# A change to a kernel

A Trainium2 kernel in Tile for eight cores. Each change is traced through the code before it is run; then its result is given, and at the end why.

## The inputs

From the reference program:

~~~python
kernel_name = 'mk_recurrent_d1_jaxref_r8_8102f9'
~~~

The reference program's inputs, by name, type and shape, before any split over the cores:

~~~text
L0_attn_x: bfloat16 [8, 1024, 128]
L0_attn_W_qk: bfloat16 [128, 1024]
L0_attn_b_qk: bfloat16 [1024]
L0_attn_W_v: bfloat16 [128, 512]
L0_attn_b_v: bfloat16 [512]
L0_attn_W_out: bfloat16 [512, 128]
L0_attn_b_out: bfloat16 [128]
L0_attn_ln_gamma: bfloat16 [128]
L0_attn_ln_beta: bfloat16 [128]
L0_ffn_Wg: bfloat16 [8, 128]
L0_ffn_W1: bfloat16 [8, 256, 128]
L0_ffn_b1: bfloat16 [8, 256]
L0_ffn_W2: bfloat16 [8, 256, 128]
L0_ffn_b2: bfloat16 [8, 256]
L0_ffn_W3: bfloat16 [8, 128, 256]
L0_ffn_b3: bfloat16 [8, 128]
~~~

## The kernel

This version passes the check below.

~~~python
from concourse import mybir
import concourse.bass as bass
BF = mybir.dt.bfloat16
F32 = mybir.dt.float32
U32 = mybir.dt.uint32
I32 = mybir.dt.int32
AF = mybir.ActivationFunctionType
ALU = mybir.AluOpType
AX = mybir.AxisListType
P = 128
NT = 8
H = 8
NE = 8
CAP = 384
NSLOT = NE * CAP
EPS = 1e-5
SHIFT = 40.0
RS2 = 2 ** -0.5
BURST = 30
def input_shard_spec():
    return {"L0_attn_x": (("core_a", "core_b", "hbm"), None, None)}
def kernel(tc, ins, outs):
    with tc.manual_schedule():
        body(tc, ins, outs)
def body(tc, ins, outs):
    nc = tc.nc
    out = outs[0]
    x = ins["L0_attn_x"]
    V, A, G, T, SP = nc.vector, nc.scalar, nc.gpsimd, nc.tensor, nc.sync
    with tc.sbuf_pool(name="c", bufs=1) as c, tc.sbuf_pool(name="w", bufs=2) as w, \
            tc.tile_pool(name="dr", bufs=1, space=bass.MemoryType.DRAM) as dr, \
            tc.psum_pool(name="ps_s", bufs=2) as ps_s, tc.psum_pool(name="ps_o", bufs=1) as ps_o, \
            tc.psum_pool(name="ps_m", bufs=2) as ps_m:
        def mt(shape, dt, name):
            return ps_m.tile(shape, dt, name=name, tag="m")
        x_sb = c.tile([P, NT, P], BF, name="x_sb")
        xv = x[0, :, :].rearrange("(p t) d -> p t d", p=P)
        SP.dma_start(out=x_sb[:, 0:4, :], in_=xv[:, 0:4, :])
        SP.dma_start(out=x_sb[:, 4:8, :], in_=xv[:, 4:8, :])
        wqk = c.tile([P, 1024], BF, name="wqk")
        SP.dma_start(out=wqk[:], in_=ins["L0_attn_W_qk"][:, :])
        wg_n = c.tile([NE, P], BF, name="wg_n")
        SP.dma_start(out=wg_n[:], in_=ins["L0_ffn_Wg"][:, :])
        bqk = c.tile([4, 256], BF, name="bqk")
        SP.dma_start(out=bqk[:], in_=ins["L0_attn_b_qk"][:].rearrange("(c f) -> c f", c=4))
        wv = c.tile([P, 512], BF, name="wv")
        SP.dma_start(out=wv[:], in_=ins["L0_attn_W_v"][:, :])
        A.preload_act_table(AF.Sqrt)
        ident = c.tile([P, P], BF, name="ident")
        G.memset(ident[:], 0.0)
        G.affine_select(out=ident[:], in_=ident[:], pattern=[[-1, P]], compare_op=ALU.not_equal,
                        fill=1.0, base=0, channel_multiplier=1)
        zer = c.tile([P, 3 * P], BF, name="zer")
        V.memset(zer[:], 0.0)
        epst = c.tile([P, 1], F32, name="epst")
        V.memset(epst[:], EPS)
        xg_d = dr.tile([NSLOT, P], BF, name="xg_d")
        eo_d = dr.tile([NSLOT, P], BF, name="eo_d")
        SP.dma_start(out=xg_d[:, :].rearrange("(p a r) h -> p a (r h)", p=P, a=8),
                     in_=zer[:].unsqueeze(1).to_broadcast([P, 8, 3 * P]))
        w1n = c.tile([P, NE, 2, P], BF, name="w1n")
        SP.dma_start(out=w1n[:], in_=ins["L0_ffn_W1"][:, :, :].rearrange("e (p c) h -> p e c h", c=2))
        w2n = c.tile([P, NE, 2, P], BF, name="w2n")
        SP.dma_start(out=w2n[:], in_=ins["L0_ffn_W2"][:, :, :].rearrange("e (p c) h -> p e c h", c=2))
        b1n = c.tile([NE, 256], BF, name="b1n")
        SP.dma_start(out=b1n[:], in_=ins["L0_ffn_b1"][:, :])
        b2n = c.tile([NE, 256], BF, name="b2n")
        SP.dma_start(out=b2n[:], in_=ins["L0_ffn_b2"][:, :])
        wo = c.tile([P, 4, P], BF, name="wo")
        SP.dma_start(out=wo[:], in_=ins["L0_attn_W_out"][:, :].rearrange("(c p) h -> p c h", p=P))
        w3n = c.tile([P, NE, 256], BF, name="w3n")
        SP.dma_start(out=w3n[:], in_=ins["L0_ffn_W3"][:, :, :].rearrange("e h f -> h e f"))
        bvn = c.tile([4, P], BF, name="bvn")
        SP.dma_start(out=bvn[:], in_=ins["L0_attn_b_v"][:].rearrange("(c f) -> c f", c=4))
        bo = c.tile([1, P], BF, name="bo")
        SP.dma_start(out=bo[:], in_=ins["L0_attn_b_out"][:].rearrange("(o h) -> o h", o=1))
        bet = c.tile([P, P], BF, name="bet")
        SP.dma_start(out=bet[:], in_=ins["L0_attn_ln_beta"][:].rearrange("(o h) -> o h", o=1).broadcast_to([P, P]))
        b3b = c.tile([P, NE * P], BF, name="b3b")
        SP.dma_start(out=b3b[:], in_=ins["L0_ffn_b3"][:, :].rearrange("(o e) h -> o (e h)", o=1).broadcast_to([P, NE * P]))
        gam = c.tile([P, P], BF, name="gam")
        SP.dma_start(out=gam[:], in_=ins["L0_attn_ln_gamma"][:].rearrange("(o h) -> o h", o=1).broadcast_to([P, P]))
        iotaE = c.tile([P, NT, NE], F32, name="iotaE")
        G.iota(iotaE[:], pattern=[[0, NT], [1, NE]], base=0, channel_multiplier=0, allow_small_or_imprecise_dtypes=True)
        eC = c.tile([P, NT, NE], F32, name="eC")
        G.iota(eC[:], pattern=[[0, NT], [CAP, NE]], base=0, channel_multiplier=0, allow_small_or_imprecise_dtypes=True)
        onesP = c.tile([P, P], BF, name="onesP")
        G.memset(onesP[:], 1.0)
        lst = c.tile([P, P], BF, name="lst")
        G.affine_select(out=lst[:], in_=onesP[:], pattern=[[1, P]], compare_op=ALU.is_gt,
                        fill=0.0, base=0, channel_multiplier=-1)
        ones = onesP[0:1, :]
        def rsqrt(y, v, n, iters=2):
            i1 = w.tile([P, n], I32, name="i1")
            V.tensor_scalar(out=i1[:], in0=v[:].bitcast(I32), scalar1=1, scalar2=None, op0=ALU.logical_shift_right)
            V.tensor_scalar(out=y.bitcast(I32), in0=i1[:], scalar1=-1.0, scalar2=1597463007.0, op0=ALU.mult, op1=ALU.add)
            a = w.tile([P, n], F32, name="nwa")
            for _ in range(iters):
                V.tensor_tensor(out=a[:], in0=y, in1=v[:], op=ALU.mult)
                V.scalar_tensor_tensor(out=a[:], in0=a[:], scalar=-0.5, in1=y, op0=ALU.mult, op1=ALU.mult)
                V.scalar_tensor_tensor(out=y, in0=a[:], scalar=1.5, in1=y, op0=ALU.add, op1=ALU.mult)
        st = c.tile([P, NT, 3], F32, name="st")
        rstd = c.tile([P, NT], F32, name="rstd")
        xn = c.tile([P, NT, P], BF, name="xn")
        xnT = c.tile([P, NT * P], BF, name="xnT")
        xT = c.tile([P, NT * P], BF, name="xT")
        def stats(pr):
            V.bn_stats(out=st[:, 2 * pr:2 * pr + 2, :].rearrange("p a b -> p (a b)"),
                       in_=x_sb[:, 2 * pr:2 * pr + 2, :].rearrange("p t d -> p d t"))
        sd = c.tile([P, NT], F32, name="sd")
        def sdev(hf):
            sl = slice(4 * hf, 4 * hf + 4)
            A.activation(out=sd[:, sl], in_=st[:, sl, 2], func=AF.Sqrt, bias=epst[:], scale=1.0 / P)
        def recip(hf):
            sl = slice(4 * hf, 4 * hf + 4)
            V.reciprocal(out=rstd[:, sl], in_=sd[:, sl])
        def warm(n, cols=384):
            ps = ps_s.tile([P, 2, 512], F32, name="s", tag="s")
            for _ in range(n):
                T.matmul(ps[:, 0, 0:cols], zer[:, 0:P], zer[:, 0:cols], start=True, stop=True)
        def norm_x(eng, t):
            eng.tensor_scalar(out=xn[:, t, :], in0=x_sb[:, t, :], scalar1=st[:, t, 1:2], scalar2=rstd[:, t:t + 1],
                              op0=ALU.subtract, op1=ALU.mult)
        def trans(dst, srcs, name, evict):
            n = len(srcs)
            tp = mt([P, 512], BF, name)
            for i, s in enumerate(srcs):
                T.transpose(tp[:, i * P:(i + 1) * P], s, ident[:])
            if evict == "a":
                A.activation(out=dst, in_=tp[:, 0:n * P], func=AF.Copy)
            else:
                V.tensor_copy(out=dst, in_=tp[:, 0:n * P])
        qT = [c.tile([P, 1024], BF, name=f"qT{i}") for i in range(4)]
        kT = [c.tile([P, 1024], BF, name=f"kT{i}") for i in range(4)]
        vA = c.tile([P, NT, H, 65], BF, name="vA")
        wqk_v = wqk[:].rearrange("p (c f j) -> p c f j", c=4, j=2)
        bqf = c.tile([P, 2, 4], F32, name="bqf")
        def proj(i, j, hf, eng="v"):
            ps = mt([P, 512], F32, "pj")
            T.matmul(ps[:], wqk_v[:, i, :, j], xnT[:, hf * 512:(hf + 1) * 512], start=True, stop=True)
            dst = (qT if j == 0 else kT)[i][:, hf * 512:(hf + 1) * 512]
            if eng == "a":
                A.activation(out=dst, in_=ps[:], func=AF.Identity, bias=bqf[:, j, i:i + 1], scale=1.0)
            else:
                V.tensor_scalar(out=dst, in0=ps[:], scalar1=bqf[:, j, i:i + 1], scalar2=None, op0=ALU.add)
        def proj_v(t):
            ps = mt([P, 512], F32, "pv_")
            T.matmul(ps[:], xnT[:, t * P:(t + 1) * P], wv[:], start=True, stop=True)
            V.tensor_copy(out=vA[:, t, :, 0:64], in_=ps[:].rearrange("p (h d) -> p h d", h=H))
        units = []
        blks = []
        for i in range(4):
            for (t0, nt) in ([(0, 4), (4, 4)] if i < 3 else [(0, 4), (4, 2), (6, 1), (7, 1)]):
                kpu = 4 // nt
                b = len(blks)
                blks.append((i, t0, nt, len(units), 8 // kpu))
                for u in range(8 // kpu):
                    units.append((i, t0, nt, [u * kpu + k for k in range(kpu)], b, u))
        NU = len(units)
        s_tiles, p_tiles = {}, {}
        def S(u):
            i, t0, nt, kts, b, _ = units[u]
            Q = nt * P
            s = ps_s.tile([P, 2, 512], F32, name="s", tag="s")
            for k, kt in enumerate(kts):
                for a in range(2):
                    T.matmul(s[:, a, k * Q:(k + 1) * Q], kT[i][a * 64:(a + 1) * 64, kt * P:(kt + 1) * P],
                             qT[i][a * 64:(a + 1) * 64, t0 * P:(t0 + nt) * P], start=True, stop=True)
            s_tiles[u] = s
        def E(u):
            pt = w.tile([P, 2, 512], BF, name="pt", tag="pt", bufs=14)
            A.activation(out=pt[:], in_=s_tiles.pop(u)[:], func=AF.Exp, scale=0.125, bias=-SHIFT)
            p_tiles[u] = pt
        o_tiles = {}
        oT = [c.tile([P, 1024], BF, name=f"oT{i}") for i in range(4)]
        rcall = c.tile([P, 2, 4, NT], F32, name="rcall")
        def PV(u):
            i, t0, nt, kts, b, k0 = units[u]
            Q = nt * P
            if b not in o_tiles:
                if b == len(blks) - 1:
                    o_tiles[b] = ps_s.tile([P, 2, 512], F32, name="s", tag="s")
                else:
                    o_tiles[b] = ps_o.tile([P, 2, 512], F32, name="o", tag="o")
            o = o_tiles[b]
            one = nt <= 2
            pt = p_tiles.pop(u)
            for k, kt in enumerate(kts):
                for a in range(2):
                    for j in range(nt):
                        off = ((a * nt + j) if one else j) * 65
                        T.matmul(o[:, 0 if one else a, off:off + 65], pt[:, a, k * Q + j * P:k * Q + (j + 1) * P],
                                 vA[:, kt, 2 * i + a, :], start=(kt == 0 and j == 0 and (a == 0 or not one)), stop=(kt == NT - 1 and j == nt - 1 and (a == 1 or not one)))
        on_t = {}
        def onorm(b):
            i, t0, nt, _, _ = blks[b]
            o = o_tiles.pop(b)
            if nt <= 2:
                ov = o[:, 0, 0:2 * nt * 65].rearrange("p (a j d) -> p a j d", a=2, j=nt)
            else:
                ov = o[:, :, 0:nt * 65].rearrange("p a (j d) -> p a j d", j=nt)
            on = w.tile([P, nt, 2, 64], BF, name="on", tag="on")
            rc = rcall[:, :, i, t0:t0 + nt]
            V.reciprocal(out=rc, in_=ov[:, :, :, 64])
            V.tensor_tensor(out=on[:].rearrange("p j a d -> p a j d"), in0=ov[:, :, :, 0:64],
                            in1=rc.unsqueeze(3).to_broadcast([P, 2, nt, 64]), op=ALU.mult)
            on_t[b] = on
        def otrans(b):
            i, t0, nt, _, _ = blks[b]
            on = on_t.pop(b)
            trans(oT[i][:, t0 * P:(t0 + nt) * P], [on[:, j, :, :].rearrange("p a d -> p (a d)") for j in range(nt)], "tpo", "v")
        wgT = c.tile([P, 2 * NE], BF, name="wgT")
        slot = c.tile([P, 2, NT], U32, name="slot")
        w12 = c.tile([P, 2, NT], F32, name="w12")
        posm = c.tile([P, NT, NE], F32, name="posm")
        gt = {}
        def g_wg(part):
            if part == 0:
                gt["sm"] = c.tile([NE, 1], F32, name="wgs")
                V.tensor_reduce(out=gt["sm"][:], in_=wg_n[:], op=ALU.add, axis=AX.X)
            elif part == 1:
                gt["nm"] = c.tile([NE, 1], F32, name="wgm")
                V.tensor_scalar(out=gt["nm"][:], in0=gt["sm"][:], scalar1=1.0 / P, scalar2=None, op0=ALU.mult)
            else:
                nm = gt["nm"]
                hl = c.tile([NE, 2, P], BF, name="wghl")
                V.tensor_scalar(out=hl[:, 0, :], in0=wg_n[:], scalar1=nm[:], scalar2=None, op0=ALU.subtract)
                V.scalar_tensor_tensor(out=hl[:, 1, :], in0=wg_n[:], scalar=nm[:], in1=hl[:, 0, :], op0=ALU.subtract, op1=ALU.subtract)
                gt["hl"] = hl
        def biasT():
            tp = mt([P, 512], BF, "tpg")
            bv = bqk[:].rearrange("c (f j) -> c f j", j=2)
            for j in range(2):
                T.transpose(tp[:, 4 * j:4 * j + 4], bv[:, :, j], ident[0:4, 0:4])
            V.tensor_copy(out=bqf[:], in_=tp[:, 0:8].rearrange("p (j c) -> p j c", j=2))
        def g_wgT():
            tp = mt([P, 512], BF, "tpg")
            for j in range(2):
                T.transpose(tp[:, 8 * j:8 + 8 * j], gt["hl"][:, j, :], ident[0:8, 0:8])
            V.tensor_copy(out=wgT[:], in_=tp[:, 0:16])
        def g_logits():
            lp = mt([P, NT, 2 * NE], F32, "lp")
            for t in range(NT):
                T.matmul(lp[:, t, :], xT[:, t * P:(t + 1) * P], wgT[:], start=True, stop=True)
            lo = c.tile([P, NT, NE], F32, name="lo")
            lg = c.tile([P, NT, NE], F32, name="lg")
            V.tensor_copy(out=lo[:], in_=lp[:, :, NE:2 * NE])
            V.tensor_tensor(out=lg[:], in0=lp[:, :, 0:NE], in1=lo[:], op=ALU.add)
            gt["lg"] = lg
        def g_top():
            lg = gt["lg"]
            m8 = c.tile([P, NT, 8], F32, name="m8")
            i8 = c.tile([P, NT, 8], U32, name="i8")
            for t in range(NT):
                V.max(out=m8[:, t, :], in_=lg[:, t, :])
            for t in range(NT):
                V.max_index(out=i8[:, t, :], in_max=m8[:, t, :], in_values=lg[:, t, :])
            gt["m8"] = m8
            idf = c.tile([P, NT, 2], F32, name="idf")
            V.tensor_copy(out=idf[:], in_=i8[:, :, 0:2])
            mk = [c.tile([P, NT, NE], BF, name=f"mk{k}") for k in range(2)]
            for k in range(2):
                V.tensor_tensor(out=mk[k][:], in0=iotaE[:], in1=idf[:, :, k:k + 1].to_broadcast([P, NT, NE]), op=ALU.is_equal)
            M = c.tile([P, NT, NE], BF, name="M")
            V.tensor_tensor(out=M[:], in0=mk[0][:], in1=mk[1][:], op=ALU.add)
            gt["mk"], gt["M"] = mk, M
        def g_pos():
            M = gt["M"]
            pp = mt([P, NT, NE], F32, "pp")
            T.matmul(pp[:, :, :], lst[:], M[:, :, :], start=True, stop=False)
            for dd in range(1, NT):
                T.matmul(pp[:, dd:NT, :], onesP[:], M[:, 0:NT - dd, :], start=False, stop=(dd == NT - 1))
            V.tensor_tensor(out=posm[:], in0=pp[:], in1=M[:], op=ALU.mult)
            posC = c.tile([P, NT, NE], F32, name="posC")
            V.tensor_tensor(out=posC[:], in0=posm[:], in1=eC[:], op=ALU.add)
            slf = c.tile([P, 2, NT], F32, name="slf")
            for k in range(2):
                ms = c.tile([P, NT, NE], F32, name=f"ms{k}")
                V.tensor_tensor(out=ms[:], in0=posC[:], in1=gt["mk"][k][:], op=ALU.mult)
                V.tensor_reduce(out=slf[:, k, :], in_=ms[:], op=ALU.add, axis=AX.X)
            V.tensor_copy(out=slot[:], in_=slf[:])
        scat = []
        def g_scatter():
            for t in range(NT):
                for k in range(2):
                    ins_ = G.indirect_dma_start(out=xg_d[:, :], out_offset=bass.IndirectOffsetOnAxis(ap=slot[:, k, t:t + 1], axis=0),
                                                in_=xn[:, t, :], in_offset=None, oob_is_err=False)
                    if scat:
                        tc.declare_no_dep(ins_.ins, group="scat", reason="scatters write disjoint rows")
                    ins_ = ins_.ins
                    tc.add_to_no_dep_group("scat", ins_)
                    scat.append(ins_)
        def g_weights():
            d = c.tile([P, NT], F32, name="d")
            th = c.tile([P, NT], F32, name="thw")
            V.tensor_tensor(out=d[:], in0=gt["m8"][:, :, 0], in1=gt["m8"][:, :, 1], op=ALU.subtract)
            V.tensor_tensor(out=d[:], in0=d[:], in1=rstd[:], op=ALU.mult)
            A.activation(out=th[:], in_=d[:], func=AF.Tanh, scale=0.5)
            for k in range(2):
                V.tensor_scalar(out=w12[:, k, :], in0=th[:], scalar1=0.5 - k, scalar2=0.5, op0=ALU.mult, op1=ALU.add)
        w1T = c.tile([P, 16, P], BF, name="w1T")
        w2T = c.tile([P, 16, P], BF, name="w2T")
        w3T = c.tile([P, 16, P], BF, name="w3T")
        bT = c.tile([P, 2, 2, NE], F32, name="bT")
        cst = c.tile([1, P], BF, name="cst")
        w3v = w3n[:].rearrange("h e (p c) -> h e c p", c=2)
        xg = c.tile([P, NE, 3, P], BF, name="xg")
        xgT = c.tile([P, NE, CAP], BF, name="xgT")
        sg, hTs = {}, {}
        def wtrans(which, k):
            dst = (w1T, w2T, w3T)[which]
            srcs = []
            for i in range(4):
                e, fc = divmod(k * 4 + i, 2)
                srcs.append(w3v[:, e, fc, :] if which == 2 else (w1n, w2n)[which][:, e, fc, :])
            trans(dst[:, k * 4:(k + 1) * 4, :].rearrange("p a b -> p (a b)"), srcs, "tpw", "v")
        def consts():
            tp = mt([P, 512], BF, "tpc")
            for k, bn in enumerate((b1n, b2n)):
                bv = bn[:].rearrange("e (f c) -> e f c", c=2)
                for cc in range(2):
                    o = (k * 2 + cc) * 8
                    T.transpose(tp[:, o:o + 8], bv[:, :, cc], ident[0:8, 0:8])
            T.transpose(tp[:, 32:36], bvn[:], ident[0:4, 0:4])
            V.tensor_copy(out=bT[:].rearrange("p k c e -> p (k c e)"), in_=tp[:, 0:32])
            bvb = c.tile([P, 4], BF, name="bvb")
            V.tensor_copy(out=bvb[:], in_=tp[:, 32:36])
            gt["bvb"] = bvb
        def consts2():
            cp = mt([1, P], F32, "cp")
            for i in range(4):
                T.matmul(cp[:], gt["bvb"][:, i:i + 1], wo[:, i, :], start=(i == 0), stop=False)
            T.matmul(cp[:], onesP[0:1, 0:1], bo[:], start=False, stop=True)
            V.tensor_copy(out=cst[:], in_=cp[:])
        def xload():
            for q in range(4):
                ld = SP.dma_start(out=xg[:, 2 * q:2 * q + 2, :, :],
                                  in_=xg_d[2 * q * CAP:(2 * q + 2) * CAP, :].rearrange("(e j p) h -> p e j h", p=P, j=3))
                for si in scat:
                    tc.add_manual_dep(ld.ins, si.name,
                                      mybir.DependencyInfo(mybir.DependencyClass.Sync, mybir.DependencyReason.DATA), reason="all scattered rows")
        def xtrans(e):
            trans(xgT[:, e, :], [xg[:, e, j, :] for j in range(3)], "tpx", "v")
        def silu(e):
            g = ps_s.tile([P, 2, 512], F32, name="s", tag="s")
            sg[e] = w.tile([P, 2, CAP], BF, name="sg", tag="sg", bufs=8)
            for fc in range(2):
                T.matmul(g[:, fc, 0:CAP], w1T[:, 2 * e + fc, :], xgT[:, e, :], start=True, stop=True)
            for fc in range(2):
                A.activation(out=sg[e][:, fc, :], in_=g[:, fc, 0:CAP], func=AF.Silu, bias=bT[:, 0, fc, e:e + 1], scale=1.0)
        def vmul(n):
            e, fc = divmod(n, 2)
            if fc == 0:
                hTs[e] = w.tile([P, 2, CAP], BF, name="hT", tag="hT", bufs=8)
            v = mt([P, CAP], F32, "v")
            T.matmul(v[:], w2T[:, n, :], xgT[:, e, :], start=True, stop=True)
            V.scalar_tensor_tensor(out=hTs[e][:, fc, :], in0=v[:], scalar=bT[:, 1, fc, e:e + 1], in1=sg[e][:, fc, :], op0=ALU.add, op1=ALU.mult)
        def eout(e):
            eo = mt([P, 3, P], F32, "eo")
            for j in range(3):
                for fc in range(2):
                    T.matmul(eo[:, j, :], hTs[e][:, fc, j * P:(j + 1) * P], w3T[:, e * 2 + fc, :], start=(fc == 0), stop=(fc == 1))
            eos = w.tile([P, 3, P], BF, name="eos", tag="eos", bufs=3)
            V.tensor_tensor(out=eos[:], in0=eo[:], in1=b3b[:, e * P:(e + 1) * P].unsqueeze(1).to_broadcast([P, 3, P]), op=ALU.add)
            SP.dma_start(out=eo_d[e * CAP:(e + 1) * CAP, :].rearrange("(j p) h -> p j h", p=P), in_=eos[:])
        G2 = c.tile([P, NT, P], F32, name="G2")
        U2 = c.tile([P, NT, P], F32, name="U2")
        bx = c.tile([P, NT, P], F32, name="bx")
        eg = c.tile([P, NT, 2, P], BF, name="eg")
        mo = c.tile([P, NT, P], F32, name="mo")
        def gather():
            for t in range(NT):
                for k in range(2):
                    G.indirect_dma_start(out=eg[:, t, k, :], out_offset=None, in_=eo_d[:, :],
                                         in_offset=bass.IndirectOffsetOnAxis(ap=slot[:, k, t:t + 1], axis=0), oob_is_err=False)
        def comb(t):
            tm = w.tile([P, P], F32, name="tm", tag="tm")
            V.tensor_scalar(out=tm[:], in0=eg[:, t, 0, :], scalar1=w12[:, 0, t:t + 1], scalar2=None, op0=ALU.mult)
            V.scalar_tensor_tensor(out=mo[:, t, :], in0=eg[:, t, 1, :], scalar=w12[:, 1, t:t + 1], in1=tm[:], op0=ALU.mult, op1=ALU.add)
        def gz(t0, nt, eng):
            sl = slice(t0, t0 + nt)
            th = w.tile([P, 4, P], F32, name="th", tag="th")
            z = w.tile([P, 4, P], F32, name="z", tag="z")
            A.activation(out=th[:, 0:nt, :], in_=mo[:, sl, :], func=AF.Tanh, scale=0.5)
            eng.tensor_scalar(out=th[:, 0:nt, :], in0=th[:, 0:nt, :], scalar1=0.5 * RS2, scalar2=0.5 * RS2, op0=ALU.mult, op1=ALU.add)
            eng.tensor_tensor(out=z[:, 0:nt, :], in0=th[:, 0:nt, :], in1=mo[:, sl, :], op=ALU.mult)
            eng.tensor_tensor(out=U2[:, sl, :], in0=z[:, 0:nt, :], in1=bx[:, sl, :], op=ALU.mult)
            V.tensor_tensor(out=G2[:, sl, :], in0=z[:, 0:nt, :], in1=gam[:].unsqueeze(1).to_broadcast([P, nt, P]), op=ALU.mult)
            eng.tensor_tensor(out=U2[:, sl, :], in0=U2[:, sl, :], in1=x_sb[:, sl, :], op=ALU.add)
        y_t = {}
        def ymm(t0, nt, pairs, last):
            if t0 not in y_t:
                y_t[t0] = mt([P, nt, P], F32, "y")
            y = y_t[t0]
            for j in range(nt):
                sl = slice((t0 + j) * P, (t0 + j + 1) * P)
                if 0 in pairs:
                    T.matmul(y[:, j, :], ones, cst[:], start=True, stop=False)
                for i in pairs:
                    T.matmul(y[:, j, :], oT[i][:, sl], wo[:, i, :], start=False, stop=(i == 3))
        def oln(t0, nt):
            y = y_t[t0]
            st2 = c.tile([P, nt, 3], F32, name=f"st2_{t0}")
            rs2 = c.tile([P, nt], F32, name=f"rs2_{t0}")
            ve = c.tile([P, nt], F32, name=f"ve2_{t0}")
            if nt == 1:
                s6 = c.tile([P, 6], F32, name=f"s6_{t0}")
                V.bn_stats(out=s6[:], in_=y[:, 0, :])
                V.bn_aggr(out=st2[:, 0, 1:3], in_=s6[:])
                V.tensor_scalar(out=ve[:], in0=st2[:, :, 2], scalar1=EPS, scalar2=None, op0=ALU.add)
            else:
                for j in range(0, nt, 2):
                    V.bn_stats(out=st2[:, j:j + 2, :].rearrange("p a b -> p (a b)"), in_=y[:, j:j + 2, :].rearrange("p t d -> p d t"))
                V.tensor_scalar(out=ve[:], in0=st2[:, :, 2], scalar1=1.0 / P, scalar2=EPS, op0=ALU.mult, op1=ALU.add)
            rsqrt(rs2[:], ve, nt)
            gt["o", t0] = (st2, rs2)
        def ofin(t0, nt):
            y = y_t.pop(t0)
            st2, rs2 = gt["o", t0]
            res = c.tile([P, nt, P], BF, name=f"res{t0}")
            for j in range(nt):
                tmp = w.tile([P, P], F32, name="tmp", tag="tmp")
                V.scalar_tensor_tensor(out=tmp[:], in0=y[:, j, :], scalar=st2[:, j, 1:2], in1=G2[:, t0 + j, :], op0=ALU.subtract, op1=ALU.mult)
                V.scalar_tensor_tensor(out=res[:, j, :], in0=tmp[:], scalar=rs2[:, j:j + 1], in1=U2[:, t0 + j, :], op0=ALU.mult, op1=ALU.add)
            every = c.tile([P, 8, nt * P], BF, name=f"every{t0}")
            with tc.collective(replica_groups=[list(range(8))], shared_outs=[every[:]], sems=1) as cc:
                (recv,) = cc.sems
                inc = cc.remote_dma_broadcast_einops(every[:], res[:].rearrange("p a b -> p (a b)"), remote_sem=recv, repeat="R p f -> S p R f")
                cc.wait_inc(recv, inc, acquire=[every[:]])
            gt["e", t0] = every
        def ostore(t0, nt):
            SP.dma_start(out=out[:, :, :].rearrange("r (p t) h -> p r (t h)", p=P)[:, :, t0 * P:(t0 + nt) * P], in_=gt["e", t0][:])
        xs = [x_sb[:, t, :] for t in range(NT)]
        xns = [xn[:, t, :] for t in range(NT)]
        warm(4)
        raw = ps_o.tile([P, 2, 1024], BF, name="o", tag="o")
        for t in range(4):
            T.transpose(raw[:, 0, t * P:(t + 1) * P], xs[t], ident[:])
        stats(0)
        stats(1)
        sdev(0)
        A.activation(out=xT[:, 0:512], in_=raw[:, 0, 0:512], func=AF.Copy)
        for t in range(4, 8):
            T.transpose(raw[:, 1, (t - 4) * P:(t - 3) * P], xs[t], ident[:])
        warm(2, 256)
        stats(2)
        recip(0)
        stats(3)
        sdev(1)
        A.preload_act_table(AF.Exp)
        A.activation(out=xT[:, 512:1024], in_=raw[:, 1, 0:512], func=AF.Copy)
        norm_x(G, 3)
        for t in range(3):
            norm_x(V, t)
        recip(1)
        norm_x(G, 7)
        tpn = mt([P, 512], BF, "tpn")
        for t in range(3):
            T.transpose(tpn[:, t * P:(t + 1) * P], xns[t], ident[:])
        biasT()
        T.transpose(tpn[:, 3 * P:4 * P], xns[3], ident[:])
        norm_x(V, 4)
        V.tensor_copy(out=xnT[:, 0:512], in_=tpn[:])
        warm(1, 256)
        norm_x(V, 5)
        norm_x(V, 6)
        g_wg(0)
        kp = mt([P, 512], F32, "pj")
        T.matmul(kp[:, 0:P], wqk_v[:, 0, :, 1], xnT[:, 0:P], start=True, stop=True)
        qp = mt([P, 512], F32, "pj")
        T.matmul(qp[:], wqk_v[:, 0, :, 0], xnT[:, 0:512], start=True, stop=True)
        A.activation(out=kT[0][:, 0:P], in_=kp[:, 0:P], func=AF.Identity, bias=bqf[:, 1, 0:1], scale=1.0)
        V.tensor_scalar(out=qT[0][:, 0:256], in0=qp[:, 0:256], scalar1=bqf[:, 0, 0:1], scalar2=None, op0=ALU.add)
        A.activation(out=qT[0][:, 256:512], in_=qp[:, 256:512], func=AF.Identity, bias=bqf[:, 0, 0:1], scale=1.0)
        g_wg(1)
        tpn = mt([P, 512], BF, "tpn")
        for t in range(4, 8):
            T.transpose(tpn[:, (t - 4) * P:(t - 3) * P], xns[t], ident[:])
        kr = mt([P, 384], F32, "pj")
        T.matmul(kr[:], wqk_v[:, 0, :, 1], xnT[:, P:512], start=True, stop=True)
        S(0)
        V.tensor_scalar(out=kT[0][:, P:512], in0=kr[:], scalar1=bqf[:, 1, 0:1], scalar2=None, op0=ALU.add)
        V.tensor_copy(out=xnT[:, 512:1024], in_=tpn[:])
        G.memset(vA[:, :, :, 64:65], 1.0)
        F = {}
        def at(u, *fs):
            F.setdefault(u, []).extend(fs)
        at(0, lambda: g_wg(2), lambda: proj(0, 1, 1))
        at(1, g_wgT, lambda: proj_v(0))
        at(2, g_logits)
        at(3, lambda: proj_v(1), g_top)
        at(4, lambda: proj_v(2))
        at(5, g_pos, g_scatter, lambda: proj(0, 0, 1))
        for k in range(5):
            at(6 + k, lambda k=k: proj_v(3 + k))
        at(11, lambda: proj(1, 1, 0))
        at(12, g_weights, consts)
        at(13, lambda: proj(1, 0, 0))
        at(17, lambda: proj(1, 1, 1))
        at(20, lambda: proj(1, 0, 1))
        for n, u in enumerate([12, 14, 15, 16, 18, 19, 21, 22, 23, 24, 25, 26]):
            at(u, lambda n=n: wtrans(n % 3, n // 3))
        at(20, xload)
        at(28, lambda: xtrans(0))
        at(29, lambda: xtrans(1))
        at(30, lambda: xtrans(2))
        def burst():
            done = 0
            for e in range(NE):
                silu(e)
                if e + 3 < NE:
                    xtrans(e + 3)
                for _ in range([0, 1, 1, 2, 2, 2, 2, 2][e]):
                    vmul(done)
                    done += 1
            return done
        def rest(done):
            seq = []
            for e in range(NE):
                while done < 2 * e + 2:
                    seq.append(lambda n=done: vmul(n))
                    done += 1
                seq.append(lambda e=e: eout(e))
            return seq
        at(27, lambda: proj(2, 1, 0))
        at(28, lambda: proj(2, 0, 0))
        at(33, lambda: proj(2, 1, 1))
        at(37, lambda: proj(2, 0, 1))
        at(39, consts2)
        at(40, gather)
        at(31, lambda: G.tensor_tensor(out=bx[:], in0=xn[:], in1=bet[:].unsqueeze(1).to_broadcast([P, NT, P]), op=ALU.add))
        at(43, lambda: proj(3, 1, 0))
        at(45, lambda: proj(3, 0, 0))
        at(48, lambda: proj(3, 1, 1))
        at(50, lambda: proj(3, 0, 1))
        at(49, lambda: comb(0), lambda: comb(1))
        at(51, lambda: comb(2), lambda: comb(3))
        at(52, lambda: gz(0, 4, V))
        at(57, lambda: comb(4), lambda: comb(5))
        at(58, lambda: comb(6), lambda: comb(7))
        at(59, lambda: gz(4, 4, G))
        pvs = {}
        for b, (i, t0, nt, u0, n) in enumerate(blks):
            for k in range(n):
                if b == 0:
                    s_ = [5, 6, 7, 8, 9, 10, 11, 12][k]
                elif b == len(blks) - 1:
                    s_ = u0 + k + 1
                elif b == 1:
                    s_ = [14, 14, 15, 16, 16, 17, 18, 18][k]
                elif b == 2:
                    s_ = [20, 20, 21, 21, 22, 22, 23, 24][k]
                else:
                    s_ = u0 + (2 if k <= 1 else k + 1)
                s_ = max(s_, u0 + k + 1)
                pvs.setdefault(s_, []).append(u0 + k)
            last = s_
            if b < len(blks) - 1:
                at(last, lambda b=b: onorm(b))
                at(last + 1, lambda b=b: otrans(b))
        at(58, lambda: ymm(0, 4, range(4), True), lambda: oln(0, 4))
        at(59, lambda: ofin(0, 4))
        at(62, lambda: ymm(4, 2, range(4), True), lambda: oln(4, 2))
        at(63, lambda: ofin(4, 2), lambda: ostore(0, 4))
        seq = []
        for u in range(NU):
            if u + 1 < NU and u != BURST:
                S(u + 1)
            E(u)
            for v in pvs.get(u, []):
                PV(v)
            for f in F.get(u, []):
                f()
            if u == BURST:
                done = burst()
                S(u + 1)
                seq = rest(done)
            elif seq:
                for _ in range(1 + u % 2):
                    if seq:
                        seq.pop(0)()
        for u in range(NU, NU + 3):
            for v in pvs.get(u, []):
                PV(v)
            if u == NU:
                onorm(len(blks) - 1)
            for f in F.get(u, []):
                f()
        ymm(6, 1, range(4), True)
        otrans(len(blks) - 1)
        oln(6, 1)
        ofin(6, 1)
        ymm(7, 1, range(4), True)
        oln(7, 1)
        ofin(7, 1)
        ostore(4, 2)
        ostore(6, 1)
        ostore(7, 1)
~~~

## The check

Each version is built for the chip and then run in the instruction-level simulator with its race detector on. The run must end, and the outputs must be finite and agree with the reference within bounds. A version can fail by a data race, a semaphore race, a deadlock, NaN or inf, wrong values, a read of memory that it has not written, or a refusal by the build. The simulator fills memory that was never written with NaN and refuses most reads of bytes that still belong to an earlier tile. Tile gives a tile its slot at its first write; tiles of one tag take their slots in the order in which the code first writes them, while other ready work may be reordered; a deadlock over slots is found when the kernel is built.

## Change 1, to the kernel above

~~~diff
--- before.py
+++ after.py
@@ -32,6 +32,8 @@
             tc.psum_pool(name="ps_s", bufs=2) as ps_s, tc.psum_pool(name="ps_o", bufs=1) as ps_o, \
             tc.psum_pool(name="ps_m", bufs=2) as ps_m:
         def mt(shape, dt, name):
+            while len(lag) >= 2:
+                lag.pop(0)()
             return ps_m.tile(shape, dt, name=name, tag="m")
         x_sb = c.tile([P, NT, P], BF, name="x_sb")
         xv = x[0, :, :].rearrange("(p t) d -> p t d", p=P)
@@ -121,15 +123,22 @@
         def norm_x(eng, t):
             eng.tensor_scalar(out=xn[:, t, :], in0=x_sb[:, t, :], scalar1=st[:, t, 1:2], scalar2=rstd[:, t:t + 1],
                               op0=ALU.subtract, op1=ALU.mult)
+        lag = []
+        hold = [False]
+        def evict_later(f):
+            if hold[0]:
+                lag.append(f)
+            else:
+                f()
+        def flush():
+            while lag:
+                lag.pop(0)()
         def trans(dst, srcs, name, evict):
             n = len(srcs)
             tp = mt([P, 512], BF, name)
             for i, s in enumerate(srcs):
                 T.transpose(tp[:, i * P:(i + 1) * P], s, ident[:])
-            if evict == "a":
-                A.activation(out=dst, in_=tp[:, 0:n * P], func=AF.Copy)
-            else:
-                V.tensor_copy(out=dst, in_=tp[:, 0:n * P])
+            evict_later(lambda: V.tensor_copy(out=dst, in_=tp[:, 0:n * P]))
         qT = [c.tile([P, 1024], BF, name=f"qT{i}") for i in range(4)]
         kT = [c.tile([P, 1024], BF, name=f"kT{i}") for i in range(4)]
         vA = c.tile([P, NT, H, 65], BF, name="vA")
@@ -139,14 +148,11 @@
             ps = mt([P, 512], F32, "pj")
             T.matmul(ps[:], wqk_v[:, i, :, j], xnT[:, hf * 512:(hf + 1) * 512], start=True, stop=True)
             dst = (qT if j == 0 else kT)[i][:, hf * 512:(hf + 1) * 512]
-            if eng == "a":
-                A.activation(out=dst, in_=ps[:], func=AF.Identity, bias=bqf[:, j, i:i + 1], scale=1.0)
-            else:
-                V.tensor_scalar(out=dst, in0=ps[:], scalar1=bqf[:, j, i:i + 1], scalar2=None, op0=ALU.add)
+            evict_later(lambda: V.tensor_scalar(out=dst, in0=ps[:], scalar1=bqf[:, j, i:i + 1], scalar2=None, op0=ALU.add))
         def proj_v(t):
             ps = mt([P, 512], F32, "pv_")
             T.matmul(ps[:], xnT[:, t * P:(t + 1) * P], wv[:], start=True, stop=True)
-            V.tensor_copy(out=vA[:, t, :, 0:64], in_=ps[:].rearrange("p (h d) -> p h d", h=H))
+            evict_later(lambda: V.tensor_copy(out=vA[:, t, :, 0:64], in_=ps[:].rearrange("p (h d) -> p h d", h=H)))
         units = []
         blks = []
         for i in range(4):
@@ -248,14 +254,17 @@
             V.tensor_tensor(out=lg[:], in0=lp[:, :, 0:NE], in1=lo[:], op=ALU.add)
             gt["lg"] = lg
         def g_top():
-            lg = gt["lg"]
             m8 = c.tile([P, NT, 8], F32, name="m8")
+            for t in range(NT):
+                V.max(out=m8[:, t, :], in_=gt["lg"][:, t, :])
+            gt["m8"] = m8
+        def g_idx():
             i8 = c.tile([P, NT, 8], U32, name="i8")
+            gt["i8"] = i8
             for t in range(NT):
-                V.max(out=m8[:, t, :], in_=lg[:, t, :])
-            for t in range(NT):
-                V.max_index(out=i8[:, t, :], in_max=m8[:, t, :], in_values=lg[:, t, :])
-            gt["m8"] = m8
+                V.max_index(out=i8[:, t, :], in_max=gt["m8"][:, t, :], in_values=gt["lg"][:, t, :])
+        def g_mask():
+            i8 = gt["i8"]
             idf = c.tile([P, NT, 2], F32, name="idf")
             V.tensor_copy(out=idf[:], in_=i8[:, :, 0:2])
             mk = [c.tile([P, NT, NE], BF, name=f"mk{k}") for k in range(2)]
@@ -270,6 +279,9 @@
             T.matmul(pp[:, :, :], lst[:], M[:, :, :], start=True, stop=False)
             for dd in range(1, NT):
                 T.matmul(pp[:, dd:NT, :], onesP[:], M[:, 0:NT - dd, :], start=False, stop=(dd == NT - 1))
+            gt["pp"] = pp
+        def g_slot():
+            pp, M = gt["pp"], gt["M"]
             V.tensor_tensor(out=posm[:], in0=pp[:], in1=M[:], op=ALU.mult)
             posC = c.tile([P, NT, NE], F32, name="posC")
             V.tensor_tensor(out=posC[:], in0=posm[:], in1=eC[:], op=ALU.add)
@@ -354,7 +366,8 @@
                 hTs[e] = w.tile([P, 2, CAP], BF, name="hT", tag="hT", bufs=8)
             v = mt([P, CAP], F32, "v")
             T.matmul(v[:], w2T[:, n, :], xgT[:, e, :], start=True, stop=True)
-            V.scalar_tensor_tensor(out=hTs[e][:, fc, :], in0=v[:], scalar=bT[:, 1, fc, e:e + 1], in1=sg[e][:, fc, :], op0=ALU.add, op1=ALU.mult)
+            evict_later(lambda: V.scalar_tensor_tensor(out=hTs[e][:, fc, :], in0=v[:], scalar=bT[:, 1, fc, e:e + 1], in1=sg[e][:, fc, :],
+                                                       op0=ALU.add, op1=ALU.mult))
         def eout(e):
             eo = mt([P, 3, P], F32, "eo")
             for j in range(3):
@@ -432,67 +445,66 @@
             SP.dma_start(out=out[:, :, :].rearrange("r (p t) h -> p r (t h)", p=P)[:, :, t0 * P:(t0 + nt) * P], in_=gt["e", t0][:])
         xs = [x_sb[:, t, :] for t in range(NT)]
         xns = [xn[:, t, :] for t in range(NT)]
-        warm(4)
-        raw = ps_o.tile([P, 2, 1024], BF, name="o", tag="o")
+        warm(5)
+        raws = [ps_o.tile([P, 2, 1024], BF, name="o", tag="o"), ps_s.tile([P, 2, 1024], BF, name="s", tag="s")]
         for t in range(4):
-            T.transpose(raw[:, 0, t * P:(t + 1) * P], xs[t], ident[:])
+            T.transpose(raws[0][:, 0, t * P:(t + 1) * P], xs[t], ident[:])
         stats(0)
         stats(1)
         sdev(0)
-        A.activation(out=xT[:, 0:512], in_=raw[:, 0, 0:512], func=AF.Copy)
+        A.activation(out=xT[:, 0:512], in_=raws[0][:, 0, 0:512], func=AF.Copy)
         for t in range(4, 8):
-            T.transpose(raw[:, 1, (t - 4) * P:(t - 3) * P], xs[t], ident[:])
-        warm(2, 256)
+            T.transpose(raws[1][:, 0, (t - 4) * P:(t - 3) * P], xs[t], ident[:])
+        warm(5, 256)
         stats(2)
         recip(0)
         stats(3)
         sdev(1)
         A.preload_act_table(AF.Exp)
-        A.activation(out=xT[:, 512:1024], in_=raw[:, 1, 0:512], func=AF.Copy)
+        A.activation(out=xT[:, 512:1024], in_=raws[1][:, 0, 0:512], func=AF.Copy)
         norm_x(G, 3)
         for t in range(3):
             norm_x(V, t)
         recip(1)
         norm_x(G, 7)
+        biasT()
         tpn = mt([P, 512], BF, "tpn")
-        for t in range(3):
+        for t in range(4):
             T.transpose(tpn[:, t * P:(t + 1) * P], xns[t], ident[:])
-        biasT()
-        T.transpose(tpn[:, 3 * P:4 * P], xns[3], ident[:])
+        V.tensor_copy(out=xnT[:, 0:512], in_=tpn[:])
+        warm(2, 256)
         norm_x(V, 4)
-        V.tensor_copy(out=xnT[:, 0:512], in_=tpn[:])
-        warm(1, 256)
         norm_x(V, 5)
+        kq = ps_s.tile([P, 2, 512], F32, name="s", tag="s")
+        T.matmul(kq[:, 0, 0:P], wqk_v[:, 0, :, 1], xnT[:, 0:P], start=True, stop=True)
+        q0 = mt([P, 512], F32, "pj")
+        T.matmul(q0[:, 0:256], wqk_v[:, 0, :, 0], xnT[:, 0:256], start=True, stop=True)
+        T.matmul(kq[:, 1, 0:256], wqk_v[:, 0, :, 0], xnT[:, 256:512], start=True, stop=True)
+        A.activation(out=kT[0][:, 0:P], in_=kq[:, 0, 0:P], func=AF.Identity, bias=bqf[:, 1, 0:1], scale=1.0)
+        A.activation(out=qT[0][:, 256:512], in_=kq[:, 1, 0:256], func=AF.Identity, bias=bqf[:, 0, 0:1], scale=1.0)
+        V.tensor_scalar(out=qT[0][:, 0:256], in0=q0[:, 0:256], scalar1=bqf[:, 0, 0:1], scalar2=None, op0=ALU.add)
+        kr = mt([P, 384], F32, "pj")
+        T.matmul(kr[:], wqk_v[:, 0, :, 1], xnT[:, P:512], start=True, stop=True)
+        V.tensor_scalar(out=kT[0][:, P:512], in0=kr[:], scalar1=bqf[:, 1, 0:1], scalar2=None, op0=ALU.add)
+        S(0)
         norm_x(V, 6)
         g_wg(0)
-        kp = mt([P, 512], F32, "pj")
-        T.matmul(kp[:, 0:P], wqk_v[:, 0, :, 1], xnT[:, 0:P], start=True, stop=True)
-        qp = mt([P, 512], F32, "pj")
-        T.matmul(qp[:], wqk_v[:, 0, :, 0], xnT[:, 0:512], start=True, stop=True)
-        A.activation(out=kT[0][:, 0:P], in_=kp[:, 0:P], func=AF.Identity, bias=bqf[:, 1, 0:1], scale=1.0)
-        V.tensor_scalar(out=qT[0][:, 0:256], in0=qp[:, 0:256], scalar1=bqf[:, 0, 0:1], scalar2=None, op0=ALU.add)
-        A.activation(out=qT[0][:, 256:512], in_=qp[:, 256:512], func=AF.Identity, bias=bqf[:, 0, 0:1], scale=1.0)
-        g_wg(1)
         tpn = mt([P, 512], BF, "tpn")
         for t in range(4, 8):
             T.transpose(tpn[:, (t - 4) * P:(t - 3) * P], xns[t], ident[:])
-        kr = mt([P, 384], F32, "pj")
-        T.matmul(kr[:], wqk_v[:, 0, :, 1], xnT[:, P:512], start=True, stop=True)
-        S(0)
-        V.tensor_scalar(out=kT[0][:, P:512], in0=kr[:], scalar1=bqf[:, 1, 0:1], scalar2=None, op0=ALU.add)
         V.tensor_copy(out=xnT[:, 512:1024], in_=tpn[:])
         G.memset(vA[:, :, :, 64:65], 1.0)
         F = {}
         def at(u, *fs):
             F.setdefault(u, []).extend(fs)
-        at(0, lambda: g_wg(2), lambda: proj(0, 1, 1))
+        at(0, lambda: proj(0, 1, 1), lambda: g_wg(1), lambda: g_wg(2))
         at(1, g_wgT, lambda: proj_v(0))
-        at(2, g_logits)
-        at(3, lambda: proj_v(1), g_top)
-        at(4, lambda: proj_v(2))
-        at(5, g_pos, g_scatter, lambda: proj(0, 0, 1))
-        for k in range(5):
-            at(6 + k, lambda k=k: proj_v(3 + k))
+        at(2, g_logits, lambda: proj_v(1))
+        at(3, lambda: proj_v(2), g_top, g_idx)
+        at(4, lambda: proj_v(3), g_mask, g_pos)
+        at(5, lambda: proj(0, 0, 1), g_slot, g_scatter)
+        for k in range(4):
+            at(6 + k, lambda k=k: proj_v(4 + k))
         at(11, lambda: proj(1, 1, 0))
         at(12, g_weights, consts)
         at(13, lambda: proj(1, 0, 0))
@@ -543,11 +555,11 @@
         for b, (i, t0, nt, u0, n) in enumerate(blks):
             for k in range(n):
                 if b == 0:
-                    s_ = [5, 6, 7, 8, 9, 10, 11, 12][k]
+                    s_ = [5, 6, 6, 7, 8, 9, 10, 11][k]
                 elif b == len(blks) - 1:
                     s_ = u0 + k + 1
                 elif b == 1:
-                    s_ = [14, 14, 15, 16, 16, 17, 18, 18][k]
+                    s_ = [13, 14, 15, 15, 16, 16, 17, 18][k]
                 elif b == 2:
                     s_ = [20, 20, 21, 21, 22, 22, 23, 24][k]
                 else:
@@ -569,9 +581,13 @@
             E(u)
             for v in pvs.get(u, []):
                 PV(v)
+            hold[0] = u < 58
+            flush()
             for f in F.get(u, []):
                 f()
             if u == BURST:
+                flush()
+                hold[0] = False
                 done = burst()
                 S(u + 1)
                 seq = rest(done)
~~~

### Trace

1. Hunks in order.
 - `mt` pops closures from `lag` until fewer than two remain (tag "m", 2 banks).
 - `lag`, `hold`, `evict_later` and `flush` are added; the evictions of `trans`, `proj` and `proj_v` go through them, and the ACT branches go.
 - `g_top` is split into `g_top`/`g_idx`/`g_mask`, and `g_pos` into `g_pos`/`g_slot`.
 - `vmul`'s eviction into `hTs` may be deferred.
 - Prologue: `raws` uses one "o" and one "s" tile, warm counts change, `biasT` moves, a `kq` tile (tag "s") and `q0` replace `kp`/`qp`, and `S(0)` moves.
 - The `F` schedule for units 0 to 10, the PV steps of blocks 0 and 1, and the flush in the main loop change.

2. Names. `mt` refers to `lag`, which `body` binds before the first call of `mt` (in `biasT`). Each closure captures its own call's `dst`, `tp`, `n`, `ps`, `v`, `e`, `fc`. `sg[e]` and `hTs[e]` are looked up late, but those entries are not replaced. `gt["i8"]`, `gt["M"]` and `gt["pp"]` are each set one function before their reader: units 3, 4, 4, then 5. This closes on the `at` lines.

3. PSUM space. "s" is 2 × 2 banks, "o" 2 banks, "m" 2 banks: 8 in all. `[P, 2, 1024]` bf16 is 4 KiB, equal to `[P, 2, 512]` fp32, so the pools keep their sizes. `raws[1][:, 0, 0:512]` lies in one bank.

4. Prologue "s" order: warm(5), raws[1], warm(5,256), warm(2,256), kq, S(0). The second warm can use the first warm's slot. raws[1]'s ACT copy is written before warm(2,256) needs a slot. kq's two ACT readers precede `S(0)`. No V or ACT instruction placed earlier depends on a later slot holder, so no cycle forms.

5. Prologue data. `biasT` writes `bqf` before all four bias reads. `xnT[:, 0:512]` is copied before `kq`, `q0` and `kr` read it. `S(0)` needs `kT[0]` columns 0:128 (ACT from kq bank 0) and `qT[0]` 0:512 (V from q0 for 0:256, ACT from kq bank 1 for 256:512); all are written above it. kq's k and q parts are in different banks, so their `start=True` flags do not clear one another, as the Trainium skill's PSUM page describes the zero region. xns 4 to 7 are normalised before the second transposes, after `recip(1)`. ACT and VectorE may both read PSUM, and nothing is on GpSimd there.

6. Do deferred K and Q reach `S` in time? A deferred eviction is emitted at the next unit's flush, at the latest, and, except in unit 30 (`BURST`), `S(u+1)` precedes the flush in unit u.
 - proj(0,1,1) at 0 is emitted at 1; S(4) is at 3.
 - proj(0,0,1) at 5 → 6; S(8) is at 7.
 - proj(1,0,0) at 13 → 14; S(16) is at 15.
 - proj(1,1,1) at 17 → 18; S(20) is at 19. proj(1,0,1) at 20 → 21; S(24) is at 23.
 - proj(2,0,0) at 28 → 29; S(32) is at 31. proj(2,1,1) at 33 → 34; S(36) is at 35. proj(2,0,1) at 37 → 38; S(40) is at 39.
 - proj(3,0,0) at 45 → 46; S(48) is at 47. proj(3,1,1) at 48 → 49; S(52) is at 51. proj(3,0,1) at 50 → 51; S(56) is at 55.
All are in time.

7. V before PV. PV comes before the flush in a unit. proj_v(0..3) at units 1 to 4 are emitted at 2 to 5; proj_v(4..7) at 6 to 9 are emitted at 7 to 10. Block 0's PV runs kt 0..7 at 5, 6, 6, 7, 8, 9, 10, 11. The tightest are kt 4 (7 against 8) and kt 7 (10 against 11). Each write precedes its read.

8. PV slots. Block 0 ends at 11, so `onorm(0)` is at 11 and `otrans(0)` at 12. Block 1's first PV is at 13, so the single "o" slot is free by then. `pt` has 14 slots: the count after E(6) is 6, and at 13 it is 14 − 8 = 6, far below 14. Block 1 ends at 18 as before.

9. Gating. At 4: proj_v(3) is deferred, then `pp` takes the other "m" slot and stays open. At 5 the flush evicts proj_v(3); proj(0,0,1) takes that slot; `g_slot` reads pp and writes `slot`; `g_scatter` follows. pp is alone in its bank for its accumulation, so the delayed read changes nothing.

10. `vmul` and `eout`: can `eout(e)` be written before the deferred write of `hTs[e]`? `burst` performs 0+1+1+2·5 = 12 vmuls, with `hold[0] = False`. The remaining list is eo0..eo5, v12, v13, eo6, v14, v15, eo7. Two items go on odd u, one on even:
 - 31: eo0, eo1; 32: eo2; 33: eo3, eo4; 34: eo5;
 - 35: v12, v13; 36: eo6; 37: v14, v15; 38: eo7.
The flush at 36 precedes eo6 and that at 38 precedes eo7. At 37 proj(2,0,1) is also pending; v15's `mt` pops it, leaving v14 and v15 for 38. The order holds by this parity.

11. Burst. xtrans(2) at 30 is deferred, and `flush()` before `burst()` writes `xgT` for expert 2. xtrans 0 and 1, and wtrans up to unit 26, are flushed earlier. xtrans 3 to 7 inside the burst are immediate.

12. "m" slots with mixed use. Two pending tiles fill both slots, and the third `mt` emits the older eviction first, so it has a slot. The delicate case is one pending tile followed by two immediate ones. In unit 33, proj(2,1,1) and otrans(3) are pending (block 3 ends at 32). eo3 pops proj and takes its slot, then is evicted by its own V add. eo4 finds `len(lag) == 1` and pops nothing; otrans(3)'s tile is still held until 34.

13. Does eo4 wait for otrans(3)'s slot? If slots were dealt strictly in rotation, eo4's matmul would wait for a V copy that stands behind eo4's own V add, a cycle. Tile gives a slot at the first write, from the slots then free. eo3's last accessor is already placed, so its slot is free and eo4 takes it, waiting only on eo3's add. No cycle follows. Other units: 12 places `consts` before any lag, 39 has `consts2` alone, and 1 to 4 have at most one immediate tile. Unit 33 is the only such place.

14. Tail. At 58 `hold[0]` becomes False and the flush emits otrans(6) from 57, before `ymm(0, 4, …)`. otrans(7) at 61 and later ones are immediate, before ymm(4,2) at 62. Nothing stays in `lag` at the end. The cross-core exchange is untouched.

15. Weighing. Every deferred write is placed before its reader, and arithmetic is unchanged. The riskiest access is eo4's slot in unit 33, closed by allocation from the free pool at the first write; next is eo6's read of `hTs[6]`, closed by the flush at 36. The remaining risk is a build-time slot deadlock at unit 33. The forecast is that the version passes.

Verdict before the run: it passes the check (chance of passing: 82 in 100).

### Result

The version passed the check.

## Why change 1 passed

A near version deadlocked:

~~~text
concourse.bass_interp.DeadlockException: Deadlock detected!
Tile eo_1165 (needed by I-1166, InstMatmult from kernel.py::373) is waiting for a slot of tag 'm' of pool 'ps_m' (bufs=2); all of that tag's slots are held by pj_1158, tpo_1160.
If the tiles on a line above must be live at the same time, raise bufs= for their tag or give some of them another tag.
Core 0, ins I-1167, InstMatmult from kernel.py::373 deadlocked waiting for instruction I-1166, InstMatmult from kernel.py::373 to start in instruction I-1167
Core 0, ins I-1168, InstMatmult from kernel.py::373 deadlocked waiting for instruction I-1167, InstMatmult from kernel.py::373 to start in instruction I-1168
[cut]
~~~

From that version to this one:

~~~diff
--- before.py
+++ after.py
@@ -33,4 +33,6 @@
             tc.psum_pool(name="ps_m", bufs=2) as ps_m:
         def mt(shape, dt, name):
+            while len(lag) >= 2:
+                lag.pop(0)()
             return ps_m.tile(shape, dt, name=name, tag="m")
         x_sb = c.tile([P, NT, P], BF, name="x_sb")
~~~

Once evictions are deferred, a tag "m" tile stays held until its closure is emitted, and the tag has two banks (`bufs=2`). The place most likely to break is a third `mt` while two closures wait in `lag`. Two lines keep it right: `while len(lag) >= 2:` and `lag.pop(0)()` emit the older eviction first, so at most one tile is pending when a new one is requested.

The near version differs only by those lines. Its message says eo_1165 waits for a slot of tag 'm' held by pj_1158 and tpo_1160: a projection and an otrans tile, both unread because their closures sit in `lag`. The evictions that would free them, a bias add and a copy, come only at the next `flush()`, after the `eout` matmul I-1166. By the schedule the likely place is unit 33, where `proj(2, 1, 1)` and `otrans(3)` precede two `eout` calls.

With the lines, the first of those calls pops the projection's eviction and takes its slot; its own add is immediate, so the second call finds that slot free while otrans still holds the other. The rule comes from the message and from Tile giving a slot at the first write.

On a chip. No chip run of this version is shown, and a pass in the simulator leaves that open.

The trace in hindsight. The forecast was right. Step 12 decided it: it names the two pending tiles of unit 33 and the `mt` loop that frees one, and the near run's holders, pj and tpo, fit that place. Step 13 reasons that eo4's slot makes no cycle, and step 15 keeps it as the remaining risk; the pass settles it.

Step 13's "Unit 33 is the only such place" holds for the case that step 12 names, a pending tile followed by two immediate ones. The loop in `mt` also acts at unit 37, where `proj(2, 0, 1)` and v14 are pending when v15 asks for a tile, as step 10 says; v14 and v15 are both deferred, so that is a different case. At unit 28 only `xtrans(0)` and `proj(2, 0, 0)` take the two slots, and no third tile is requested.

One clause is false as worded. Step 14 puts "otrans(7) at 61 and later ones" before `ymm(4, 2)` at 62, but that order holds for otrans(7) alone: otrans(8) is written at 63, before `ymm(6, 1, …)`, and otrans(9) after the loop, before `ymm(7, 1, …)`. Each still precedes its own reader, so the conclusion stands.

The unit numbers of steps 6, 7 and 10 recount correctly; in step 7, kt 5 and kt 6 are as tight as the kt 4 and kt 7 it names, one unit each.

To carry over. When PSUM evictions are deferred under `tc.manual_schedule()`, count in each schedule unit the tiles whose reader is not yet emitted against the tag's `bufs`, and check that a new allocation whose own reader is immediate first emits enough of those readers.
